# A change to a kernel

A Trainium2 kernel in raw Bass. Each change is traced through the code before it is run; then its result is given, and at the end why.

## The inputs

From the reference program:

~~~python
kernel_name = 'mk_decoder_postln_d2_seqx_r4_038e91'
~~~

The reference program's inputs, by name, type and shape:

~~~text
x: float32 [32, 256, 256]
ctx_1024: float32 [32, 77, 256]
mask_BxS2_ik0: int32 [32, 77]
L0_attn_Wq: float32 [256, 256]
L0_attn_bq: float32 [256]
L0_attn_Wk: float32 [256, 256]
L0_attn_bk: float32 [256]
L0_attn_Wv: float32 [256, 256]
L0_attn_bv: float32 [256]
L0_attn_Wo: float32 [256, 256]
L0_attn_bo: float32 [256]
L0_xattn_w_q: float32 [256, 256]
L0_xattn_w_kv: float32 [256, 512]
L0_xattn_w_proj: float32 [256, 256]
L0_xattn_b_proj: float32 [256]
L0_xattn_g_x: float32 [256]
L0_xattn_b_x: float32 [256]
L0_xattn_g_kv: float32 [256]
L0_xattn_b_kv: float32 [256]
L0_ffn_attn_mask: bool [1024, 1024]
L0_ffn_Wg: float32 [256, 16]
L0_ffn_Wq: float32 [16, 256, 64]
L0_ffn_bq: float32 [16, 64]
L0_ffn_Wkv: float32 [16, 256, 128]
L0_ffn_bkv: float32 [16, 128]
L0_ffn_Wo: float32 [16, 64, 256]
L0_ffn_bo: float32 [256]
L0_ffn_ln_g: float32 [256]
L0_ffn_ln_b: float32 [256]
L1_attn_g: float32 [256]
L1_attn_W_in: float32 [1024, 256]
L1_attn_W_out: float32 [256, 512]
L1_attn_conv_w: float32 [512, 4]
L1_attn_conv_b: float32 [512]
L1_attn_W_x: float32 [33, 512]
L1_attn_W_dt: float32 [512, 1]
L1_attn_b_dt: float32 [512]
L1_attn_A_log: float32 [512, 16]
L1_attn_D: float32 [512]
L1_xattn_Wq: float32 [256, 256]
L1_xattn_bq: float32 [256]
L1_xattn_Wk: float32 [256, 256]
L1_xattn_bk: float32 [256]
L1_xattn_Wv: float32 [256, 256]
L1_xattn_bv: float32 [256]
L1_xattn_Wo: float32 [256, 256]
L1_xattn_bo: float32 [256]
L1_ffn_w_gate: float32 [1024, 256]
L1_ffn_w_up: float32 [1024, 256]
L1_ffn_w_down: float32 [256, 1024]
~~~

## The kernel

This version passes the check below. Parts that the changes do not touch are left out, as marked.

~~~python
import concourse.bass as bass
from concourse import mybir
from contextlib import ExitStack
fp32 = mybir.dt.float32
bf16 = mybir.dt.bfloat16
i32 = mybir.dt.int32
ALU = mybir.AluOpType
ACT = mybir.ActivationFunctionType
AX = mybir.AxisListType
P = 128
B = 32
S = 256
D = 256
T = S // P
C = D // P
# ... lines 16 to 29 left out
    def sb(self, name, shape, dt=fp32):
        return self.ctx.enter_context(self.nc.sbuf_tensor(f"{self.name}_{name}", shape, dt))
    def ps(self, name, shape, dt=fp32):
        return self.ctx.enter_context(self.nc.psum_tensor(f"{self.name}_{name}", shape, dt))
    def sem(self, name):
        return self.nc.alloc_semaphore(name=f"{self.name}_{name}")
    def block(self):
        return self.ctx.enter_context(self.nc.Block())
class Chain:
    def __init__(self, eng, sem, per_turn):
        self.eng, self.sem, self.per_turn, self.done, self.turn = eng, sem, per_turn, 0, None
    def begin(self, turn):
        assert self.turn is None
        self.base, self.turn, self.n = self.done, turn, 0
    def end(self, turns):
        assert self.n == self.per_turn, (self.n, self.per_turn)
        self.done, self.turn = self.base + turns * self.per_turn, None
    def mark(self, ins):
        ins.then_inc(self.sem, 1)
        if self.turn is None:
            self.done += 1
        else:
            self.n += 1
    def wait(self):
        if self.turn is None:
            self.eng.wait_ge(self.sem, self.done)
        else:
            self.eng.wait_ge(self.sem, self.turn * self.per_turn + (self.base + self.n))
    def __call__(self, ins):
        self.mark(ins)
        self.wait()
def in_turns(eng, step, turns, per, around, link=None):
# ... lines 62 to 87 left out
        link(v.scalar_tensor_tensor(out=rest[:, :] if k == 1 else out[:, :], in0=parts[:, k, :],
                                    scalar=pick[:, k:k + 1], in1=rest[:, :], op0=ALU.mult, op1=ALU.add))
# ... lines 90 to 92 left out
        self.ident = st.sb("ident", [P, P])
# ... lines 94 to 105 left out
def linear_attention(nc, x_in, x_out, wqT, bq, wkvT, bkv, woT, bo, ident_d, blocks_d):
    PER = 4
# ... lines 108 to 112 left out
    with Stage(nc, "la") as st:
        sb, ps, sem = st.sb, st.ps, st.sem
        ident = sb("ident", [P, P])
# ... lines 116 to 148 left out
        w_loaded = sem("w_loaded")
        x_loaded = [sem(f"x_loaded{b}") for b in range(PER)]
        y_stored = [sem(f"y_stored{p}") for p in range(2)]
        xT_made, xT_copied = sem("xT_made"), sem("xT_copied")
# ... lines 153 to 157 left out
        proj_made, res_added = sem("proj_made"), sem("res_added")
        var_ready, rstd_ready, y_ready = sem("var_ready"), sem("rstd_ready"), sem("y_ready")
        dve_chain, pool_chain = sem("dve_chain"), sem("pool_chain")
        block = st.block()
        loads = ((ident[:, :], ident_d), (blocks[:, :], blocks_d),
                 (wq[:, :, :], wqT.rearrange("(c p) f -> p c f", p=P)),
                 (wkv[:, :, :], wkvT.rearrange("(c p) f -> p c f", p=P)),
                 (wo[:, :, :], woT.rearrange("(c p) f -> p c f", p=P)),
                 (bq_c[:, :], bq),
                 (bkv_r[:, :], bkv.partition_broadcast(P)),
# ... lines 168 to 304 left out
        def _(dve):
# ... lines 306 to 309 left out
            def residual(j, b):
                p = b % 2
                dve.wait_ge(proj_made, number(j, b) + 1)
                dve.wait_ge(biased, number(j, b) + 1)
                dve.tensor_tensor(r[:, p], pY[:, :, :], x[:, b], ALU.add).then_inc(res_added, 1)
                dve.wait_ge(res_added, number(j, b) + 1)
                for t in range(T):
                    last = dve.bn_stats(stats[:, p, t, :], r[:, p, t, :])
                link(last)
                dve.memset(spacer[:, :], 0.0)
                for t in range(T):
                    last = dve.bn_aggr(mv[:, p, t, :], stats[:, p, t, :])
                last.then_inc(var_ready, 1)
# ... lines 323 to 360 left out
def cross_attention(nc, name, x_in, x_out, ctx_d, wq_d, wkv_d, wo_d, bo_d, ident_d, heads_d,
# ... lines 362 to 370 left out
    with Stage(nc, name) as st:
        sb, ps, sem = st.sb, st.ps, st.sem
        ident = sb("ident", [P, P])
# ... lines 374 to 434 left out
        w_loaded, setup_done = sem("w_loaded"), sem("setup_done")
        x_loaded = [sem(f"x_loaded{b}") for b in range(4)]
        c_loaded = [sem(f"c_loaded{b}") for b in range(4)]
        y_stored = [sem(f"y_stored{p}") for p in range(2)]
        n_var, n_rstd_ready, n_ready = sem("n_var"), sem("n_rstd_ready"), sem("n_ready")
        xT_made, xT_copied, cT_made, cT_copied = sem("xT_made"), sem("xT_copied"), sem("cT_made"), sem("cT_copied")
# ... lines 441 to 448 left out
        oT_made, oT_ready, proj_made, res_added = sem("oT_made"), sem("oT_ready"), sem("proj_made"), sem("res_added")
        var_ready, rstd_ready, y_ready = sem("var_ready"), sem("rstd_ready"), sem("y_ready")
# ... lines 451 to 455 left out
        loads = [(ident[:, :], ident_d), (head_of[:, :], heads_d),
# ... lines 457 to 464 left out
        def batches(eng, batch, link=None):
# ... lines 466 to 472 left out
        def _(sp):
            for dst, src in loads:
                sp.dma_start(dst, src).then_inc(w_loaded, 16)
            def load_x(b, at):
                sp.dma_start(x[:, b], batch_tiles(x_in, at)).then_inc(x_loaded[b], 16)
# ... lines 478 to 651 left out
        def _(act):
# ... lines 653 to 723 left out
            def norm_apply(j, b):
# ... lines 725 to 728 left out
                act.activation(cn[:, p, :], cx[:, b, :], ACT.Identity, bias=n_shift[0:CTX, p, T:T + 1],
                               scale=n_rstd[0:CTX, p, T:T + 1]).then_inc(n_ready, 1)
# ... lines 731 to 826 left out
        def _(dve):
# ... lines 828 to 871 left out
            def residual(j, b):
                p = b % 2
                dve.wait_ge(proj_made, number(j, b) + 1)
                dve.wait_ge(bias_added, number(j, b) + 1)
                if not (type(j) is int and j == 0 and b < 2):
                    dve.wait_ge(y_ready, number(j, b) - 1)
                link(dve.tensor_tensor(r[:, p], pG[0][:, :].rearrange("p (t d) -> p t d", t=T), x[:, b], ALU.add))
                dve.sem_inc(res_added, 1)
            def moments(j, b):
                p = b % 2
                for t in range(T):
                    last = dve.bn_stats(stats[:, p, t, :], r[:, p, t, :])
                link(last)
                dve.memset(spacer[:, :], 0.0)
                for t in range(T):
                    last = dve.bn_aggr(mv[:, p, t, :], stats[:, p, t, :])
                last.then_inc(var_ready, 1)
# ... lines 889 to 912 left out
def cross_attention_in_halves(nc, name, x_in, x_out, ctx_d, wq_d, wkv_d, wo_d, bo_d, ident_d, heads_d,
# ... lines 914 to 923 left out
    with Stage(nc, name) as st:
        sb, ps, sem = st.sb, st.ps, st.sem
        ident = sb("ident", [P, P])
# ... lines 927 to 989 left out
        w_loaded, setup_done = sem("w_loaded"), sem("setup_done")
        x_loaded = [sem(f"x_loaded{b}") for b in range(4)]
        c_loaded = [sem(f"c_loaded{b}") for b in range(4)]
        y_stored = [sem(f"y_stored{p}") for p in range(2)]
        n_var, n_rstd_ready, n_ready = sem("n_var"), sem("n_rstd_ready"), sem("n_ready")
        xT_made, xT_copied, cT_made, cT_copied = sem("xT_made"), sem("xT_copied"), sem("cT_made"), sem("cT_copied")
# ... lines 996 to 1004 left out
        oT_made, oT_ready, proj_made, res_added = sem("oT_made"), sem("oT_ready"), sem("proj_made"), sem("res_added")
        var_ready, rstd_ready, y_ready = sem("var_ready"), sem("rstd_ready"), sem("y_ready")
# ... lines 1007 to 1011 left out
        loads = [(ident[:, :], ident_d), (head_of[:, :], heads_d),
# ... lines 1013 to 1020 left out
        def batches(eng, batch, link=None):
# ... lines 1022 to 1028 left out
        def _(sp):
            for dst, src in loads:
                sp.dma_start(dst, src).then_inc(w_loaded, 16)
            def load_x(b, at):
                sp.dma_start(x[:, b], batch_tiles(x_in, at)).then_inc(x_loaded[b], 16)
# ... lines 1034 to 1216 left out
        def _(act):
# ... lines 1218 to 1289 left out
            def norm_apply(j, b):
# ... lines 1291 to 1294 left out
                act.activation(cn[:, p, :], cx[:, b, :], ACT.Identity, bias=n_shift[0:CTX, p, T:T + 1],
                               scale=n_rstd[0:CTX, p, T:T + 1]).then_inc(n_ready, 1)
# ... lines 1297 to 1395 left out
        def _(dve):
# ... lines 1397 to 1446 left out
            def residual(j, b):
                p = b % 2
                dve.wait_ge(proj_made, number(j, b) + 1)
                dve.wait_ge(bias_added, number(j, b) + 1)
                if not (type(j) is int and j == 0 and b < 2):
                    dve.wait_ge(y_ready, number(j, b) - 1)
                link(dve.tensor_tensor(r[:, p], pG[0][:, :].rearrange("p (t d) -> p t d", t=T), x[:, b], ALU.add))
                dve.sem_inc(res_added, 1)
            def moments(j, b):
                p = b % 2
                for t in range(T):
                    last = dve.bn_stats(stats[:, p, t, :], r[:, p, t, :])
                link(last)
                dve.memset(spacer[:, :], 0.0)
                for t in range(T):
                    last = dve.bn_aggr(mv[:, p, t, :], stats[:, p, t, :])
                last.then_inc(var_ready, 1)
# ... lines 1464 to 1493 left out
def expert_attention(nc, x_in, x_out, wg_d, wq_d, wkv_d, wo_d, bqkv_d, bo_d, ln_d, ident_d, iota_d, posmask_d,
# ... lines 1495 to 1499 left out
    WS = 4
    PER = 7
# ... lines 1502 to 1506 left out
    with Stage(nc, "ea") as outer:
        ident = outer.sb("ident", [P, P])
# ... lines 1509 to 1521 left out
        w_loaded = [outer.sem(f"w_loaded{q}") for q in range(WS)]
# ... lines 1523 to 1539 left out
        with Stage(nc, "route") as st:
# ... lines 1541 to 1563 left out
            x_loaded = [sem(f"x_loaded{g}") for g in range(NG)]
# ... lines 1565 to 1567 left out
            sel_ready, slots_made, slots_copied, chain = sem("sel_ready"), sem("slots_made"), sem("slots_copied"), sem("chain")
            block = st.block()
            loads = [(ident[:, :], ident_d), (wg[:, :, :], wg_d.rearrange("(c p) e -> p c e", p=P)),
# ... lines 1571 to 1695 left out
        with Stage(nc, "expert") as st:
# ... lines 1697 to 1713 left out
            out_made, out_copied, chain = sem("out_made"), sem("out_copied"), sem("chain")
# ... lines 1715 to 1846 left out
        with Stage(nc, "scatter") as st:
# ... lines 1848 to 1864 left out
            py = [ps(f"py{k}", [P, 2, D]) for k in range(2)]
            y_stored = sem("y_stored")
            slots_ready, turn_made, turn_copied, y_made = sem("slots_ready"), sem("turn_made"), sem("turn_copied"), sem("y_made")
            res_added, biased, var_ready = sem("res_added"), sem("biased"), sem("var_ready")
            rstd_ready, shift_ready = sem("rstd_ready"), sem("shift_ready")
            z_ready, scaled, r2_added, y_ready = sem("z_ready"), sem("scaled"), sem("r2_added"), sem("y_ready")
            chain, pool_chain = sem("chain"), sem("pool_chain")
# ... lines 1872 to 1909 left out
            def _(act):
# ... lines 1911 to 1919 left out
                def normalise(out, src, n, which, ready):
                    for t in range(2):
                        at = 2 * which + t
                        last = act.activation(out[:, t, :], src[:, t, :], ACT.Identity, bias=shift[:, n % 2, at:at + 1],
                                              scale=rstd[:, n % 2, at:at + 1])
# ... lines 1925 to 1964 left out
            def _(dve):
                def moments(src, n, which):
                    for t in range(2):
                        last = dve.bn_stats(stats[:, which, t, :], src[:, t, :])
                    link(last)
                    dve.memset(spacer[:, :], 0.0)
                    for t in range(2):
                        last = dve.bn_aggr(mv[:, n % 2, 2 * which + t, :], stats[:, which, t, :])
                    return last
                def first(k):
                    dve.wait_ge(y_made, k + 1)
                    at_least(dve, z_ready, k - R + 1)
                    dve.tensor_tensor(r[:, k % R], py[k % 2][:, :, :], pair_tiles(k), ALU.add).then_inc(res_added, 1)
                def second(k):
                    dve.wait_ge(scaled, k + 1)
# ... lines 1980 to 1984 left out
                for k in range(BUNDLES + 1):
# ... lines 1986 to 1989 left out
                    if k < NU:
                        dve.wait_ge(res_added, k + 1)
# ... lines 1992 to 2000 left out
                    if k < BUNDLES:
                        last.then_inc(var_ready, 1)
def mamba(nc, x_in, x_out, ct_dram, g_d, win_d, wout_d, conv_d, wx_d, dtp_d, alog_d, ident_d):
    DI = wout_d.shape[0]
    IC = DI // P
    N = alog_d.shape[2]
    GB = 2
    NG = B // GB
    TT = GB * T
    GS = GB * S
# ... lines 2011 to 2014 left out
    with Stage(nc, "ma") as st:
        sb, ps, sem = st.sb, st.ps, st.sem
        ident = sb("ident", [P, P])
        twice = sb("twice", [P, P])
        skip = sb("skip", [P, IC, P])
        gain = sb("gain", [P, C])
        win = sb("win", [P, C, 2 * DI])
        wout = sb("wout", [P, IC, D])
        wx = sb("wx", [P, IC, 2 * N + 1])
        wx_cols = sb("wx_cols", [P, IC, 2 * N + 1])
        ones = sb("ones", [1, P])
        conv = sb("conv", [P, IC, 5])
        dtp = sb("dtp", [P, 3, IC])
        A = sb("A", [P, IC, N])
# ... lines 2029 to 2039 left out
        xnT = sb("xnT", [P, C, GS])
        xc = sb("xc", [P, 2, IC, GS])
        sz = sb("sz", [P, 2, TT, DI])
        dt = sb("dt", [P, 2, IC, GS])
        b_t = sb("b_t", [P, 2, TT, N])
        ct = sb("ct", [P, GS])
# ... lines 2046 to 2048 left out
        uT = sb("uT", [P, 2, TT, DI])
        bu = sb("bu", [P, 2, TT, DI])
# ... lines 2051 to 2054 left out
        gT = sb("gT", [P, TT, DI])
# ... lines 2056 to 2060 left out
        rstd = sb("rstd", [P, TT])
        y = sb("y", [P, TT, D])
# ... lines 2063 to 2069 stand in the diff
        tap_ready = sem("tap_ready")
        xT_made, xT_copied, in_made, conv_done = sem("xT_made"), sem("xT_copied"), sem("in_made"), sem("conv_done")
        z_made, z_copied, silu_done, sz_ready = sem("z_made"), sem("z_copied"), sem("silu_done"), sem("sz_ready")
# ... lines 2073 to 2078 left out
        a_ready, scanned, multiplied = sem("a_ready"), sem("scanned"), sem("multiplied")
        summed, gated, yv_made, yv_copied, out_made = sem("summed"), sem("gated"), sem("yv_made"), sem("yv_copied"), sem("out_made")
# ... lines 2081 to 2090 stand in the diff
            return sum(n for k, n in table.items() if k <= s)
        def groups(eng, group, link=None, turns=NG // 2 - 1):
# ... lines 2093 to 2107 left out
        def _(sp):
            def load_x(g):
                sp.dma_start(x[:, :, :], xf_in[g]).then_inc(x_loaded, 16)
            def load_xr(g):
                sp.dma_start(xr[:, :, :], xf_in[g]).then_inc(xr_loaded, 16)
# ... lines 2113 to 2116 left out
            def store_c(g, par):
                sp.wait_ge(ct_copied, g + 1)
                sp.dma_start(ct_dram[par], ct[0:2 * N + 1, :]).then_inc(ct_stored, 16)
            def store_y(g, half):
                sp.wait_ge(y_ready, 2 * g + (half + 1))
                sp.dma_start(xf_out[g][:, 2 * half:2 * half + 2, :], y[:, 2 * half:2 * half + 2, :]).then_inc(y_stored, 16)
            def group(g, par, first, last):
                for s in range(N):
                    if s == 1 and not last and not (type(g) is int and g + 2 >= NG):
                        sp.wait_ge(xT_made, 2 * g + 4)
                        load_x(g + 2)
# ... lines 2128 to 2136 left out
                    sp.wait_ge(multiplied, K * g + (IC * s + 12))
                    if s + 4 < N:
# ... lines 2139 to 2149 stand in the diff
            for s in range(4):
                load_c(0, 0, s)
# ... lines 2152 to 2154 left out
            sp.wait_ge(y_stored, 16 * (2 * NG + 2))
        @block.tensor
        def _(pe):
            def turn_x(n, c):
                if c == 0:
                    pe.wait_ge(rdiag_ready, n + 1)
                if not (type(n) is int and n == 0):
                    pe.wait_ge(z_copied if c else uT_copied, 4 * n)
                for t in range(TT):
                    last = pe.matmul(pm[c][:, t * P:(t + 1) * P], x[:, t, c * P:(c + 1) * P], rdiag[:, t, :],
                                     start=True, stop=True)
                last.then_inc(xT_made, 1)
            def project_x(n, f, c):
                if c == 0:
                    if f > 0:
                        pe.wait_ge(conv_done, IC * n + f)
                    else:
                        pe.wait_ge(xT_copied, 2 * n + 2)
                last = pe.matmul(pm[0][:, :], win[:, c, f * P:(f + 1) * P], xnT[:, c, :], start=(c == 0), stop=(c == C - 1))
                if c == C - 1:
                    last.then_inc(in_made, 1)
            def project_z(n, t, c, first):
# ... lines 2177 to 2184 stand in the diff
                        pe.wait_ge(y_ready, 2 * n - 2)
                last = pe.matmul(pm[1][:, :], xnT[:, c, t * P:(t + 1) * P], win[:, c, DI:2 * DI], start=(c == 0), stop=(c == C - 1))
                if c == C - 1:
                    last.then_inc(z_made, 1)
            def parameters(n, par, c):
                if c == 0:
                    pe.wait_ge(silu_done, n + 1)
                last = pe.matmul(pm[0][0:2 * N + 1, :], wx[:, c, :], xc[:, par, c, :], start=(c == 0), stop=(c == IC - 1))
                if c == IC - 1:
                    last.then_inc(ct_made, 1)
            def spread_l(n):
                pe.wait_ge(ct_copied, n + 1)
                pe.matmul(pm[0][:, :], ones[:, :], ct[0:1, :], start=True, stop=True).then_inc(l_made, 1)
            def turn_b(n):
                pe.wait_ge(l_used, 2 * n + 2)
                for t in range(TT):
                    last = pe.transpose(pm[0][:, t * P:(t + 1) * P], ct[:, t * P:(t + 1) * P], ident[:, :])
# ... lines 2202 to 2234 left out
            def turn_gated(g, t, prep):
                if t == 0:
                    pe.wait_ge(gated, TT * g + 2 * TT)
                    if prep:
                        pe.wait_ge(xT_copied, 2 * g + 6)
                    elif prep is False:
                        pe.wait_ge(z_copied, TT * g + 2 * TT)
# ... lines 2242 to 2246 left out
            def project_out(g, t, piece):
                if t == 0 and piece == 0:
                    pe.wait_ge(yv_copied, TT * g + TT)
                    pe.wait_ge(xr_loaded, 16 * g + 16)
                if t == 2 and piece == 0:
                    pe.wait_ge(y_ready, 2 * g + 1)
# ... lines 2253 to 2266 left out
            def group(g, par, first, last):
                n, prep = g + 1, not last
                done = 0
                for s in range(N):
                    for c in range(IC):
# ... lines 2272 to 2282 left out
                        if 1 <= s < 1 + IC and c == 3 and prep:
                            for k in range(C):
                                project_x(n, s - 1, k)
# ... lines 2286 to 2297 left out
                        if (s, c) in Z and prep:
# ... lines 2299 to 2313 stand in the diff
            turn_b(0)
# ... lines 2315 to 2319 left out
            pe.wait_ge(y_ready, 2 * NG - 2)
# ... lines 2321 to 2324 left out
                    project_out(NG - 1, t, piece)
# ... lines 2326 to 2336 stand in the diff
                    act.activation(square[:, t, :], x[:, t, :], ACT.Square, accum_out=ssq[:, t:t + 1]).then_inc(ssq_ready, 1)
# ... lines 2338 to 2346 stand in the diff
            def silu_z(g, par):
                act.wait_ge(z_copied, TT * g + TT)
                act.activation(sz[:, par], sz[:, par], ACT.Silu).then_inc(sz_ready, 1)
            def copy_parameters(n):
                act.wait_ge(ct_made, n + 1)
                act.wait_ge(ct_stored, 16 * n + 16)
                act.activation(ct[0:2 * N + 1, :], pm[0][0:2 * N + 1, :], ACT.Copy).then_inc(ct_copied, 1)
            def copy_b(n, par):
                act.wait_ge(b_made, n + 1)
                act.activation(b_t[:, par], pm[0][:, :].rearrange("p (t k) -> p t k", t=TT)[:, :, 1:N + 1], ACT.Copy).then_inc(b_copied, 1)
            def step_size(n, par, half):
                if half == 0:
                    act.wait_ge(l_made, n + 1)
                    if not (type(n) is int and n == 0):
# ... lines 2361 to 2365 left out
            def step_exp(n, half):
                act.wait_ge(l_used, 2 * n + (half + 1))
                act.activation(av[:, 2 * half:2 * half + 2, :], av[:, 2 * half:2 * half + 2, :], ACT.Exp, scale=-1.0).then_inc(w_ready, 1)
# ... lines 2369 to 2371 left out
            def copy_uT(n, par, c):
                act.wait_ge(uT_made, IC * n + (c + 1))
                act.activation(uT[:, par, :, c * P:(c + 1) * P], pm[0][:, :].rearrange("p (t d) -> p t d", t=TT),
                               ACT.Copy).then_inc(uT_copied, 1)
            def copy_gated(g, t):
                act.wait_ge(yv_made, TT * g + (t + 1))
                act.activation(yv[:, :, t * P:(t + 1) * P], pm[1][:, :].rearrange("p (c t) -> p c t", c=IC),
                               ACT.Copy).then_inc(yv_copied, 1)
# ... lines 2380 to 2387 left out
            def decay(g, par, s):
                for c in range(IC):
# ... lines 2390 to 2392 left out
                    act.activation(a[:, s % 2, c, :].rearrange("p (b t) -> p b t", b=GB)[:, :, 1:S],
                                   dt[:, par, c, :].rearrange("p (b t) -> p b t", b=GB)[:, :, 1:S],
                                   ACT.Exp, scale=A[:, c, s:s + 1]).then_inc(a_ready, 1)
            SQUARES = {2: (0, 1), 3: (2,), 4: (3,)}
            def group(g, par, first, last):
                n, prep, np_ = g + 1, not last, 1 - par
                ahead = not (type(g) is int and g + 2 >= NG)
                for s in range(N):
# ... lines 2401 to 2441 left out
                    if s == 9 and prep:
                        step_exp(n, 1)
                    if s == 10 and prep:
                        step_log(n, 0)
                    if s == 13 and prep:
# ... lines 2447 to 2474 stand in the diff
            groups(act, group, turns=NG // 2 - 2)
# ... lines 2476 to 2478 left out
        def _(pool):
            link = Chain(pool, pool_chain, 2 * (2 + 2))
# ... lines 2481 to 2484 left out
            def rms_diagonal(n):
                link.wait()
                if not (type(n) is int and n == 0):
# ... lines 2488 to 2496 left out
            def scale_tile(g, par, s):
# ... lines 2498 to 2501 left out
                pool.tensor_tensor(bu[:, s % 2, t, :], uT[:, par, t, :],
                                   b_t[:, par, t, s:s + 1].broadcast_to([P, DI]), ALU.mult).then_inc(pool_tile_ready, 1)
# ... lines 2504 to 2506 left out
            def rstd_of(g, half):
                k = slice(2 * half, 2 * half + 2)
                pool.wait_ge(var_ready, 2 * g + (half + 1))
# ... lines 2510 to 2512 left out
            def group(g, par, first, last):
                n, prep = g + 1, not last
                ahead = not (type(g) is int and g + 2 >= NG)
# ... lines 2516 to 2528 left out
            pool.memset(eps6[:, :], 1e-6 * D)
# ... lines 2530 to 2536 stand in the diff
            rms_diagonal(0)
# ... lines 2538 to 2543 left out
                rstd_of(NG - 1, half)
# ... lines 2545 to 2553 stand in the diff
                    link.wait()
                last = dve.scalar_tensor_tensor(out=out[:, :, k:S], in0=src[:, :, 0:S - k], scalar=conv[:, f, 3 - k:4 - k],
                                                in1=out[:, :, k:S], op0=ALU.mult, op1=ALU.add)
                if k < 3:
                    link.mark(last)
                else:
                    last.then_inc(conv_done, 1)
# ... lines 2561 to 2574 left out
            def step_input(n, par, c):
                dve.wait_ge(dt_ready, IC * n + (c + 1))
                dve.tensor_tensor(u[:, c, :], dt[:, par, c, :], xc[:, par, c, :], ALU.mult).then_inc(u_ready, 1)
# ... lines 2578 to 2591 left out
            def gate(g, par, t):
# ... lines 2593 to 2595 left out
                dve.tensor_tensor(gT[:, t, :], py[:, t, :], sz[:, par, t, :], ALU.mult).then_inc(gated, 1)
# ... lines 2597 to 2602 left out
            def y_var(g, half):
# ... lines 2604 to 2607 left out
                last.then_inc(var_ready, 1)
            def finish(g, t):
                if t % 2 == 0:
                    dve.wait_ge(rstd_ready, 2 * g + (t // 2 + 1))
                    dve.wait_ge(y_stored, 32 * g + 16 * (t // 2 + 1))
                last = dve.tensor_scalar(y[:, t, :], pm[1][:, (t % 2) * D:(t % 2 + 1) * D], mv[:, t, 0:1], rstd[:, t:t + 1],
                                         ALU.subtract, ALU.mult)
                if t % 2 == 1:
                    last.then_inc(y_ready, 1)
# ... lines 2617 to 2619 left out
            def group(g, par, first, last):
                n, prep, ahead = g + 1, not last, not (type(g) is int and g + 2 >= NG)
                for s in range(N):
                    for c in range(IC):
# ... lines 2624 to 2626 left out
                        if 2 <= s < 2 + IC and c in (1, 2) and prep:
                            for k in ((1,), (2, 3))[c - 1]:
                                convolve(n, 1 - par, s - 2, k)
# ... lines 2630 to 2641 left out
                        if prep and (s, c) in INPUTS:
                            step_input(n, 1 - par, INPUTS[s, c])
# ... lines 2644 to 2655 stand in the diff
                last = dve.tensor_scalar(skip[:, c, :], ident[:, :], dtp[:, 2, c:c + 1], None, ALU.mult)
            link(last)
            dve.sem_inc(setup_done, 1)
            dve.sem_inc(bu_turned, 2 * IC)
            dve.sem_inc(scanned, 8)
# ... lines 2661 to 2667 stand in the diff
                lost_part(0, half)
                for c in (2 * half, 2 * half + 1):
# ... lines 2670 to 2681 left out
def bit_ffn(nc, x_in, x_out, weights_ahead):
    ident, wgu_f, wd_f, wsum, I = (weights_ahead.ident, weights_ahead.wgu_f, weights_ahead.wd_f, weights_ahead.wsum,
                                   weights_ahead.I)
    IC = I // P
    ROUND = 12582912.0
    FLOOR = 1e-5
    NT = 2 * B
    XB = 8
    BT = 2 * XB
    with Stage(nc, "ff") as st:
        sb, ps, sem = st.sb, st.ps, st.sem
# ... lines 2693 to 2712 left out
        hunit = sb("hunit", [P, 4])
        hscale = sb("hscale", [P, 4])
# ... lines 2715 to 2720 stand in the diff
        veps = sb("veps", [P, 4])
        rstd = sb("rstd", [P, 4])
        y = sb("y", [P, 2, T, D])
        pgate, pup = ps("pgate", [P, I]), ps("pup", [P, I])
        px, ph, pd = ps("px", [P, T, C, P]), ps("ph", [P, IC, P]), ps("pd", [P, 512])
        ones_ready, wtotal_made, wmean_ready, w_ready = sem("ones_ready"), sem("wtotal_made"), sem("wmean_ready"), sem("w_ready")
        x_loaded = [sem(f"x_loaded{b}") for b in range(XB)]
        y_stored = [sem(f"y_stored{p}") for p in range(2)]
        xs_ready, fgu_ready, xr_ready, w_clipped = sem("xs_ready"), sem("fgu_ready"), sem("xr_ready"), sem("w_clipped")
# ... lines 2730 to 2736 stand in the diff
        AROUND = (-2, -1, 0, 1, 2, 3, 4)
        def lead(slot, *slots):
            for n in slots:
                slot(n % 2, *[divmod(n + d, BT) if n + d >= 0 else None for d in AROUND])
        def tiles(eng, slot, link=None):
            def step(*around):
                slot((around[2][1]) % 2, *around)
            in_turns(eng, step, TURNS, BT, AROUND, link)
            for n in (NT, NT + 1):
                slot(n % 2, *[divmod(n + d, BT) if n + d < NT else None for d in AROUND])
        def count(tile):
            j, k = tile
            return BT * j + (k + 1)
# ... lines 2750 to 2756 left out
        def _(sp):
            for b in range(XB):
                sp.dma_start(x[:, b], batch_tiles(x_in, b)).then_inc(x_loaded[b], 16)
            for p in range(2):
                sp.sem_inc(y_stored[p], 16)
            def store(j, b):
                sp.wait_ge(y_ready, BT * j + (2 * (b + 1) + 4))
                sp.dma_start(batch_tiles(x_out, XB * j + b), y[:, b % 2]).then_inc(y_stored[b % 2], 16)
            with sp.Fori(0, TURNS - 1) as j:
                for b in range(XB):
                    store(j, b)
                    sp.dma_start(x[:, b], batch_tiles(x_in, XB * j + (b + XB))).then_inc(x_loaded[b], 16)
            for b in range(XB):
                store(TURNS - 1, b)
            for p in range(2):
                sp.wait_ge(y_stored[p], 16 * (B // 2 + 1))
        @block.tensor
        def _(pe):
            def is_first(tile):
                return type(tile[0]) is int and tile == (0, 0)
# ... lines 2777 to 2783 left out
                                         wgu[:, m, c, half * 512:(half + 1) * 512], start=(c == 0), stop=(c == C - 1))
                last.then_inc(done, 1)
# ... lines 2786 to 2792 stand in the diff
                    last = pe.matmul(pd[:, 0:D], hT[:, k % 2, c, :], wd[:, c, :], start=(c == 0), stop=(c == IC - 1))
                last.then_inc(down_made, 1)
# ... lines 2795 to 2800 left out
            def turn_h(tile):
                k = tile[1]
                pe.wait_ge(hr_ready, count(tile))
# ... lines 2804 to 2806 left out
            def slot(odd, n_2, n_1, n, n1, n2, n3, n4):
                if n1 is not None:
                    if not odd or n1[1] % 2 == 0:
                        pe.wait_ge(xT_copied, batch_count(n1))
                    pe.wait_ge(g_ready, count(n1))
# ... lines 2812 to 2814 left out
                if n1 is not None:
                    pe.wait_ge(h_ready, count(n1))
# ... lines 2817 to 2822 left out
            pe.matmul(pd[:, 0:3], ones[:, :], wsum[:, :], start=True, stop=True).then_inc(wtotal_made, 1)
# ... lines 2824 to 2827 left out
        def _(act):
            def gate(tile):
                k = tile[1]
                if k % 2 == 0:
# ... lines 2832 to 2837 stand in the diff
                act.activation(hr[:, k % 2], h[:, k % 2], ACT.Copy, scale=hscale[:, k % 4:k % 4 + 1],
                               bias=ROUND).then_inc(hr_ready, 1)
            def scale_x(tile):
# ... lines 2841 to 2843 left out
                for t in range(T):
                    last = act.activation(xr[:, t], x[:, m % XB, t], ACT.Copy, scale=xscale[:, m % 4, t:t + 1], bias=ROUND)
                last.then_inc(xr_ready, 1)
            def copy_h(tile):
                k = tile[1]
                act.wait_ge(hT_made, count(tile))
                act.activation(hT[:, k % 2], ph[:, :, :], ACT.Copy, bias=-ROUND).then_inc(hT_copied, 1)
            def copy_x(tile):
                k = tile[1]
                act.wait_ge(xT_made, batch_count(tile))
                act.activation(xT[:, k // 2 % 2], px[:, :, :, :], ACT.Copy, bias=-ROUND).then_inc(xT_copied, 1)
# ... lines 2855 to 2860 stand in the diff
                    scale_h(n)
# ... lines 2862 to 2865 left out
            def weight(m):
                w, q = weights[m]
                act.wait_ge(w_clipped, m + 1)
# ... lines 2869 to 2874 stand in the diff
            lead(slot, -1)
# ... lines 2876 to 2878 left out
        def _(pool):
# ... lines 2880 to 2884 left out
            def factor_d(tile):
# ... lines 2886 to 2891 stand in the diff
                pool.wait_ge(var_ready, count(tile))
                if k % 2 == 0:
                    pool.wait_ge(y_stored[b % 2], 16 * (XB // 2) * j + 16 * (b // 2 + 1))
                link(pool.tensor_tensor(veps[:, q:q + 1], mv[:, q, 1:2], eps[:, :], ALU.add))
                link(pool.tensor_tensor(rstd[:, q:q + 1], veps[:, q:q + 1], minus_half[:, :], ALU.pow))
                pool.tensor_tensor(pool_spacer[:, :], eps[:, :], eps[:, :], ALU.add)
# ... lines 2898 to 2903 stand in the diff
                    finish(n_2)
                if not odd and n4 is not None:
                    factors_x(n4)
# ... lines 2907 to 2912 stand in the diff
        @block.vector
        def _(dve):
            def unit_and_scale(unit, scale, top):
                link(dve.tensor_scalar(unit, top, FLOOR, 1.0 / 127.0, ALU.max, ALU.mult))
                return dve.reciprocal(scale, unit)
            def top_x(tile):
                j, k = tile
                m = k // 2
                dve.wait_ge(x_loaded[m], 16 * j + 16)
                link(dve.tensor_reduce(xtop[:, m % 4], x[:, m], AX.X, ALU.max, apply_absolute_value=True))
                unit_and_scale(xunit[:, m % 4], xscale[:, m % 4], xtop[:, m % 4]).then_inc(xs_ready, 1)
            def hidden(tile):
                k = tile[1]
                q = k % 4
                dve.wait_ge(g_ready, count(tile) + 1)
                dve.wait_ge(up_made, count(tile))
                link(dve.scalar_tensor_tensor(out=h[:, k % 2], in0=pup[:, :], scalar=fgu[:, k // 2 % 4, k % 2, 1:2], in1=g[:, k % 2],
                                              op0=ALU.mult, op1=ALU.mult))
# ... lines 2931 to 2945 stand in the diff
            def slot(odd, n_2, n_1, n, n1, n2, n3, n4):
# ... lines 2947 to 2956 stand in the diff
                dve.tensor_scalar(w, w, ROUND - 1.0, ROUND + 1.0, ALU.max, ALU.min).then_inc(w_clipped, 1)
            dve.memset(ones[:, :], 1.0).then_inc(ones_ready, 1)
            dve.wait_ge(wtotal_made, 1)
            link(dve.tensor_scalar(wmean[:, :], pd[:, 0:3], 1.0 / (I * D), FLOOR, ALU.mult, ALU.max))
# ... lines 2961 to 2968 stand in the diff
            lead(slot, -2, -1)
            weight(2)
# ... lines 2971 to 3003 left out
    src = {name: _np.asarray(a) for name, a in inputs.items()}
# ... lines 3005 to 3053 left out
~~~

## The check

Each version is built for the chip and then run in the instruction-level simulator with its race detector on. The run must end, and the outputs must be finite and agree with the reference within bounds. A version can fail by a data race, a semaphore race, a deadlock, NaN or inf, wrong values, a read of memory that it has not written, or a refusal by the build. The simulator fills memory that was never written with NaN and refuses most reads of bytes that still belong to an earlier tile.

## Change 1, to the kernel above

~~~diff
--- before.py
+++ after.py
@@ -2063,7 +2063,7 @@
         py = ps("py", [P, TT, DI])
         pbu = [ps(f"pbu{k}", [P, GS]) for k in range(2)]
         pm = [ps(f"pm{k}", [P, GS]) for k in range(2)]
-        w_loaded, x_loaded, xr_loaded, y_stored = sem("w_loaded"), sem("x_loaded"), sem("xr_loaded"), sem("y_stored")
+        first_loaded, win_loaded, late_loaded, x_loaded, xr_loaded, y_stored = sem("first_loaded"), sem("win_loaded"), sem("late_loaded"), sem("x_loaded"), sem("xr_loaded"), sem("y_stored")
         ct_stored = sem("ct_stored")
         c_loaded = [sem(f"c_loaded{k}") for k in range(4)]
         setup_done, ssq_ready, rdiag_ready = sem("setup_done"), sem("ssq_ready"), sem("rdiag_ready")
@@ -2081,10 +2081,12 @@
         var_ready, rstd_ready, y_ready = sem("var_ready"), sem("rstd_ready"), sem("y_ready")
         act_chain, dve_chain, pool_chain = sem("act_chain"), sem("dve_chain"), sem("pool_chain")
         block = st.block()
-        loads = [(ident[:, :], ident_d), (gain[:, :], g_d), (win[:, :, :], win_d.rearrange("(c p) f -> p c f", p=P)),
-                 (wout[:, :, :], wout_d.rearrange("(c p) f -> p c f", p=P)),
-                 (wx_cols[:, :, :], wx_d.rearrange("(c p) f -> p c f", p=P)),
-                 (conv[:, :, :], conv_d), (dtp[:, :, :], dtp_d), (A[:, :, :], alog_d)]
+        first_loads = [(ident[:, :], ident_d), (A[:, :, :], alog_d), (gain[:, :], g_d)]
+        late_loads = [(conv[:, :, :], conv_d), (dtp[:, :, :], dtp_d),
+                      (wx_cols[:, :, :], wx_d.rearrange("(c p) f -> p c f", p=P)),
+                      (wout[:, :, :], wout_d.rearrange("(c p) f -> p c f", p=P))]
+        first_x = [pm[0], pbu[0], pbu[1], py[:, 0, :]]
+        first_z = [pm[1], py[:, 1, :], py[:, 2, :], py[:, 3, :]]
         DVE_TILES = {1: 1, 7: 2, 8: 1, 9: 1, 10: 1, 15: 1}
         POOL_TILES = {2: 1, 3: 1, 4: 1, 5: 1, 6: 1, 9: 1, 10: 1, 11: 1}
         def tiles_until(table, s):
@@ -2139,11 +2141,14 @@
                         load_c(g, par, s + 4)
                     elif not last:
                         load_c(g + 1, 1 - par, s + 4 - N)
-            for dst, src in loads:
-                sp.dma_start(dst, src).then_inc(w_loaded, 16)
+            load_x(0)
+            for dst, src in first_loads:
+                sp.dma_start(dst, src).then_inc(first_loaded, 16)
+            sp.dma_start(win[:, :, :], win_d.rearrange("(c p) f -> p c f", p=P)).then_inc(win_loaded, 16)
+            for dst, src in late_loads:
+                sp.dma_start(dst, src).then_inc(late_loaded, 16)
             sp.sem_inc(y_stored, 32)
             sp.sem_inc(ct_stored, 16)
-            load_x(0)
             sp.wait_ge(xT_made, 2)
             load_x(1)
             store_c(0, 0)
@@ -2177,8 +2182,6 @@
                 if c == 0:
                     if t > 0:
                         pe.wait_ge(z_copied, TT * n + t)
-                    elif type(n) is int and n == 0:
-                        pe.wait_ge(xT_copied, 2)
                     elif first:
                         pe.wait_ge(z_copied, TT * n)
                     else:
@@ -2299,15 +2302,20 @@
                             project_z(n, *Z[s, c], first)
                         if (s, c) in U and prep:
                             turn_u(n, U[s, c])
-            pe.wait_ge(w_loaded, 16 * len(loads))
-            pe.wait_ge(setup_done, 1)
             for c in range(C):
                 turn_x(0, c)
+            pe.wait_ge(xT_copied, 2)
+            pe.wait_ge(win_loaded, 16)
             for f in range(IC):
                 for c in range(C):
-                    project_x(0, f, c)
+                    last = pe.matmul(first_x[f][:, :], win[:, c, f * P:(f + 1) * P], xnT[:, c, :], start=(c == 0), stop=(c == C - 1))
+                last.then_inc(in_made, 1)
+            for t in range(TT):
                 for c in range(C):
-                    project_z(0, f, c, True)
+                    last = pe.matmul(first_z[t][:, :], xnT[:, c, t * P:(t + 1) * P], win[:, c, DI:2 * DI], start=(c == 0), stop=(c == C - 1))
+                last.then_inc(z_made, 1)
+            pe.wait_ge(setup_done, 2)
+            pe.wait_ge(late_loaded, 16 * len(late_loads))
             for c in range(IC):
                 parameters(0, 0, c)
             spread_l(0)
@@ -2326,11 +2334,11 @@
         @block.scalar
         def _(act):
             link = Chain(act, act_chain, 0)
-            def copy_z(n, par, t):
+            def copy_z(n, par, t, src=pm[1]):
                 if t == 0 and not (type(n) is int and n < 2):
                     act.wait_ge(gated, TT * n)
                 act.wait_ge(z_made, TT * n + (t + 1))
-                act.activation(sz[:, par, t, :], pm[1][:, :], ACT.Copy).then_inc(z_copied, 1)
+                act.activation(sz[:, par, t, :], src[:, :], ACT.Copy).then_inc(z_copied, 1)
             def squares(n, tiles):
                 act.wait_ge(x_loaded, 16 * n + 16)
                 for t in tiles:
@@ -2338,9 +2346,9 @@
             def copy_xT(n, c):
                 act.wait_ge(xT_made, 2 * n + (c + 1))
                 act.activation(xnT[:, c, :], pm[c][:, :], ACT.Copy, scale=gain[:, c:c + 1]).then_inc(xT_copied, 1)
-            def first_tap(n, par, f):
+            def first_tap(n, par, f, src=pm[0]):
                 act.wait_ge(in_made, IC * n + (f + 1))
-                act.activation(xc[:, par, f, :], pm[0][:, :], ACT.Identity, bias=conv[:, f, 4:5], scale=conv[:, f, 3:4]).then_inc(tap_ready, 1)
+                act.activation(xc[:, par, f, :], src[:, :], ACT.Identity, bias=conv[:, f, 4:5], scale=conv[:, f, 3:4]).then_inc(tap_ready, 1)
             def silu_x(n, par):
                 act.wait_ge(conv_done, IC * n + IC)
                 act.activation(xc[:, par], xc[:, par], ACT.Silu).then_inc(silu_done, 1)
@@ -2447,28 +2455,31 @@
                         copy_z(n, np_, 1)
                     if s == 14 and prep:
                         copy_uT(n, np_, 1)
-            act.wait_ge(w_loaded, 16 * len(loads))
             act.preload_act_table_set("natural_log_exp_and_others")
+            act.wait_ge(first_loaded, 16 * len(first_loads))
             link(act.activation(A[:, :, :], A[:, :, :], ACT.Exp))
             link(act.activation(A[:, :, :], A[:, :, :], ACT.Copy, scale=-1.0))
             squares(0, range(TT))
             act.wait_ge(setup_done, 1)
             for c in range(C):
                 copy_xT(0, c)
-            for t in range(TT):
-                first_tap(0, 0, t)
-                copy_z(0, 0, t)
-            squares(1, range(TT))
+            act.wait_ge(late_loaded, 16 * len(late_loads))
+            for f in range(IC):
+                first_tap(0, 0, f, first_x[f])
+            for t in range(2):
+                copy_z(0, 0, t, first_z[t])
             silu_x(0, 0)
+            for t in range(2, TT):
+                copy_z(0, 0, t, first_z[t])
             act.preload_act_table_set("natural_log_exp_and_others")
             copy_parameters(0)
             for half in range(2):
                 step_size(0, 0, half)
+                step_exp(0, half)
             copy_b(0, 0)
             for half in range(2):
-                step_exp(0, half)
-            for half in range(2):
                 step_log(0, half)
+            squares(1, range(TT))
             for c in range(IC):
                 copy_uT(0, 0, c)
             scale_b(0, 0, 0)
@@ -2530,7 +2541,7 @@
             pool.memset(eps5[:, :], LN_EPS)
             pool.memset(ones[:, :], 1.0)
             link(pool.memset(minus_half[:, :], -0.5))
-            pool.wait_ge(w_loaded, 16 * len(loads))
+            pool.wait_ge(first_loaded, 16 * len(first_loads))
             pool.sem_inc(multiplied, 2 * IC)
             pool.sem_inc(summed, 2 * IC)
             rms_of(0)
@@ -2545,9 +2556,9 @@
         @block.vector
         def _(dve):
             link = Chain(dve, dve_chain, 2 * (2 + 2 * IC + 2))
-            def convolve(n, par, f, k):
+            def convolve(n, par, f, k, bank=pm[0]):
                 out = xc[:, par, f, :].rearrange("p (b t) -> p b t", b=GB)
-                src = pm[0][:, :].rearrange("p (b t) -> p b t", b=GB)
+                src = bank[:, :].rearrange("p (b t) -> p b t", b=GB)
                 if k == 1:
                     dve.wait_ge(tap_ready, IC * n + (f + 1))
                 else:
@@ -2644,12 +2655,13 @@
                         scan(g, s, c)
                         if c < DVE_TILES.get(s + 1, 0):
                             scale_tile(g, par, s + 1, c)
+            dve.memset(ct[:, :], 0.0)
             for p in range(2):
-                dve.memset(a[:, p], 0.0)
-            dve.memset(ct[:, :], 0.0)
-            dve.wait_ge(w_loaded, 16 * len(loads))
+                dve.memset(a[:, p, :, :].rearrange("p c (b t) -> p c b t", b=GB)[:, :, :, 0:1], 0.0)
+            dve.wait_ge(first_loaded, 16 * len(first_loads))
+            dve.tensor_scalar(gain[:, :], gain[:, :], float(D) ** 0.5, None, ALU.mult).then_inc(setup_done, 1)
             dve.tensor_scalar(twice[:, :], ident[:, :], 2.0, None, ALU.mult)
-            link(dve.tensor_scalar(gain[:, :], gain[:, :], float(D) ** 0.5, None, ALU.mult))
+            dve.wait_ge(late_loaded, 16 * len(late_loads))
             dve.tensor_copy(wx[:, :, 0:1], wx_cols[:, :, 2 * N:2 * N + 1])
             dve.tensor_copy(wx[:, :, 1:2 * N + 1], wx_cols[:, :, 0:2 * N])
             for c in range(IC):
@@ -2661,7 +2673,7 @@
             dve.sem_inc(gated, TT)
             for f in range(IC):
                 for k in range(1, 4):
-                    convolve(0, 0, f, k)
+                    convolve(0, 0, f, k, first_x[f])
             for half in range(2):
                 one_plus(0, half)
             for half in range(2):
@@ -2715,6 +2727,7 @@
         fd = sb("fd", [P, 4])
         hr = sb("hr", [P, 2, I])
         hT = sb("hT", [P, 2, IC, P], bf16)
+        scaled = sb("scaled", [P, 2, D])
         r = sb("r", [P, 4, D])
         stats = sb("stats", [P, 4, 6])
         mv = sb("mv", [P, 4, 2])
@@ -2730,7 +2743,7 @@
         xT_made, xT_copied = sem("xT_made"), sem("xT_copied")
         gate_made, up_made, g_ready, h_ready, hs_ready = sem("gate_made"), sem("up_made"), sem("g_ready"), sem("h_ready"), sem("hs_ready")
         fd_ready, hr_ready, hT_made, hT_copied = sem("fd_ready"), sem("hr_ready"), sem("hT_made"), sem("hT_copied")
-        down_made, res_added, var_ready, y_ready = sem("down_made"), sem("res_added"), sem("var_ready"), sem("y_ready")
+        down_made, d_scaled, r_ready, var_ready, y_ready = sem("down_made"), sem("d_scaled"), sem("r_ready"), sem("var_ready"), sem("y_ready")
         chain, pool_chain = sem("chain"), sem("pool_chain")
         block = st.block()
         TURNS = NT // BT
@@ -2786,7 +2799,7 @@
             def down(tile):
                 k = tile[1]
                 pe.wait_ge(hT_copied, count(tile))
-                pe.wait_ge(res_added, count(tile))
+                pe.wait_ge(d_scaled, count(tile))
                 if is_first(tile):
                     pe.wait_ge(w_ready, 3)
                 for c in range(IC):
@@ -2832,6 +2845,12 @@
                     act.wait_ge(fgu_ready, batch_count(tile))
                 act.wait_ge(gate_made, count(tile))
                 act.activation(g[:, k % 2], pgate[:, :], ACT.Silu, scale=fgu[:, k // 2 % 4, k % 2, 0:1]).then_inc(g_ready, 1)
+            def scale_down(tile):
+                k = tile[1]
+                act.wait_ge(down_made, count(tile))
+                act.wait_ge(fd_ready, count(tile))
+                act.wait_ge(r_ready, count(tile))
+                act.activation(scaled[:, k % 2], pd[:, 0:D], ACT.Copy, scale=fd[:, k % 4:k % 4 + 1]).then_inc(d_scaled, 1)
             def scale_h(tile):
                 k = tile[1]
                 act.wait_ge(hs_ready, count(tile))
@@ -2855,6 +2874,8 @@
             def slot(odd, n_2, n_1, n, n1, n2, n3, n4):
                 if n1 is not None:
                     gate(n1)
+                if n_2 is not None:
+                    scale_down(n_2)
                 if odd and n3 is not None:
                     scale_x(n3)
                 if n is not None:
@@ -2869,6 +2890,7 @@
                 act.activation(q, w, ACT.Copy, bias=-ROUND).then_inc(w_ready, 1)
             act.activation(warm[:, :], wsum[:, 0:1], ACT.Silu)
             act.sem_inc(g_ready, 1)
+            act.sem_inc(d_scaled, 1)
             weight(0)
             lead(slot, -4, -3, -2)
             weight(1)
@@ -2886,6 +2908,10 @@
                 k = tile[1] % 4
                 pool.wait_ge(hs_ready, count(tile))
                 pool.tensor_tensor(fd[:, k:k + 1], hunit[:, k:k + 1], wmean[:, 2:3], ALU.mult).then_inc(fd_ready, 1)
+            def residual(tile):
+                k = tile[1]
+                pool.wait_ge(d_scaled, count(tile) + 1)
+                pool.tensor_tensor(r[:, k % 4, :], scaled[:, k % 2], x[:, k // 2, k % 2, :], ALU.add).then_inc(r_ready, 1)
             def finish(tile):
                 j, k = tile
                 q, b = k % 4, k // 2
@@ -2898,6 +2924,8 @@
                 pool.tensor_scalar(y[:, b % 2, k % 2, :], r[:, q, :], mv[:, q, 0:1], rstd[:, q:q + 1],
                                    ALU.subtract, ALU.mult).then_inc(y_ready, 1)
             def slot(odd, n_2, n_1, n, n1, n2, n3, n4):
+                if n_2 is not None:
+                    residual(n_2)
                 if n is not None:
                     factor_d(n)
                 if n_2 is not None:
@@ -2907,6 +2935,7 @@
             link = Chain(pool, pool_chain, 2 * BT)
             pool.memset(eps[:, :], LN_EPS)
             link(pool.memset(minus_half[:, :], -0.5))
+            pool.sem_inc(r_ready, 2)
             pool.wait_ge(wmean_ready, 1)
             lead(slot, -4, -3, -2, -1)
             tiles(pool, slot, link)
@@ -2931,15 +2960,9 @@
                 dve.sem_inc(h_ready, 1)
                 link(dve.tensor_reduce(htop[:, q:q + 1], h[:, k % 2], AX.X, ALU.max, apply_absolute_value=True))
                 unit_and_scale(hunit[:, q:q + 1], hscale[:, q:q + 1], htop[:, q:q + 1]).then_inc(hs_ready, 1)
-            def residual(tile):
-                j, k = tile
-                q = k % 4
-                dve.wait_ge(down_made, count(tile))
-                dve.wait_ge(fd_ready, count(tile))
-                dve.wait_ge(y_ready, count(tile))
-                link(dve.scalar_tensor_tensor(out=r[:, q, :], in0=pd[:, 0:D], scalar=fd[:, q:q + 1],
-                                              in1=x[:, k // 2, k % 2, :], op0=ALU.mult, op1=ALU.add))
-                dve.sem_inc(res_added, 1)
+            def moments(tile):
+                q = tile[1] % 4
+                dve.wait_ge(r_ready, count(tile) + 2)
                 link(dve.bn_stats(stats[:, q, :], r[:, q, :]))
                 dve.memset(spacer[:, :], 0.0)
                 dve.bn_aggr(mv[:, q, :], stats[:, q, :]).then_inc(var_ready, 1)
@@ -2947,10 +2970,10 @@
                 if n is not None:
                     hidden(n)
                 if n_2 is not None:
-                    residual(n_2)
+                    moments(n_2)
                 if not odd and n4 is not None:
                     top_x(n4)
-            link = Chain(dve, chain, 6 * BT)
+            link = Chain(dve, chain, 5 * BT)
             def weight(m):
                 w, _ = weights[m]
                 link(dve.tensor_scalar(w, w, wscale[:, m:m + 1], ROUND, ALU.mult, ALU.add))
@@ -2961,8 +2984,6 @@
             dve.sem_inc(wmean_ready, 1)
             link(dve.reciprocal(wscale[:, :], wmean[:, :]))
             dve.sem_inc(h_ready, 1)
-            dve.sem_inc(res_added, 1)
-            dve.sem_inc(y_ready, 4)
             weight(0)
             lead(slot, -4, -3)
             weight(1)
~~~

### Trace

1. Hunks in order.
   - mamba: `w_loaded` splits into `first_loaded`, `win_loaded`, `late_loaded`; the lists are reordered; `first_x`/`first_z` name eight PSUM regions.
   - SP issues `load_x(0)` first. PE loses the n == 0 branch of `project_z`; its prologue writes eight banks.
   - ACT: `copy_z` and `first_tap` take a source; the prologue is reordered and `squares(1)` moves later.
   - Pool waits `first_loaded`. DVE: `convolve` takes a bank, `a` is cleared in one column, `setup_done` rises twice.
   - bit_ffn: `scaled` is added; `res_added` gives way to `d_scaled` and `r_ready`; the residual moves from DVE to ACT plus Pool; the DVE chain goes from 6 to 5 per tile; `dve.sem_inc(res_added, 1)` and `dve.sem_inc(y_ready, 4)` go.

2. Loads. Could a weight be read early? PE reads `win` after `win_loaded` 16 (one DMA). ACT reads A after `first_loaded` 48 (three DMAs), and `conv` and `dtp` after `late_loaded` 64 (four). DVE reads `gain` and `ident` after 48, and `conv`, `wx_cols`, `dtp` after 64. PE waits `setup_done` 2 and `late_loaded` 64 before `parameters`. Every wait uses the full total, so no partial count passes for a landed buffer.

3. `setup_done`. Can ACT's wait for 1 be met before `gain` is scaled? The first increment rides on the gain `tensor_scalar`; the `sem_inc` comes later, behind `link(last)` on the same queue. The Trainium skill's PSUM page calls the VectorE queue strict FIFO, so the scaled gain comes first.

4. PE prologue banks. `py` is `[P, TT, DI]` with TT = 4 and 512 fp32 per row, so `py[:, t, :]` is one bank; with pbu and pm the eight targets are distinct. pm[0] and pm[1] hold the transposed x until `pe.wait_ge(xT_copied, 2)`. When is pm[0] rewritten? `parameters` waits `silu_done` 1, which follows `conv_done` 4, so all four `first_x` banks are drained. py rows 1 to 3 are read by `copy_z`, issued before `copy_parameters`; PE passes `ct_copied` in `spread_l` before any later use. Matmul zero regions are per bank, so no group clears another's bits.

5. Removed PE waits on `w_loaded` and `setup_done` before `turn_x`. It reads x and rdiag; `rdiag_ready` follows Pool, which follows `ssq_ready`, which follows ACT's `x_loaded`. That chain covers both operands.

6. `a` memset. `[:, :, :, 0:1]` of "p c (b t)" clears t = 0 for both b; `decay` writes `1:S`. Every column `scan` reads is still written.

7. ACT order. Does `step_exp(0, 0)` before the second `step_size` stall? It waits `l_used` 1. Previously `copy_b` preceded both `step_exp` calls, and `b_made` needs `l_used` 2, so the step sizes alone raised it. The lines that raise it are left out; nothing printed shows a cycle. `squares(1)` still waits `x_loaded` 32 itself.

8. bit_ffn, new counters, tile index i, count = i + 1. `d_scaled` starts at 1 and is i + 2 after `scale_down(i)`. `down(i)` waits i + 1, meaning pd was drained for i - 1. `residual(i)` waits i + 2, its own tile. `r_ready` starts at 2 and is i + 3 after `residual(i)`. `scale_down(i)` waits i + 1, meaning residual i - 2 has left `scaled[:, i % 2]`. `moments(i)` waits i + 3. All agree for i = 0, 1 and 63.
   Pool reads only SBUF (`scaled`, `x`) and ACT reads pd, legal for both. The first use of pd by `down` also waits `w_ready` 3, which follows the read of the column sums through `wscale`.

9. `mv` and `r` reuse. The removed `dve.wait_ge(y_ready, count(tile))` guarded slot q against finish i - 4. `residual(i)` is issued on Pool after `finish(i - 1)`, whose `link` waits are on Pool instructions later than `finish(i - 4)` and so cover it, and `moments(i)` waits for `residual(i)`, so that hazard closes. The DVE chain falls by one link per tile (`hidden` 4, `moments` 1) plus `top_x`'s two per two tiles: formerly 2 + 2 + 2 in links, now 5 × BT; the one removed link matches 6 to 5.

10. `y_ready`. The initial `dve.sem_inc(y_ready, 4)` is gone; who still counts on those 4? The DVE wait that used them went too. SP's store, untouched by the diff, reads: `sp.wait_ge(y_ready, BT * j + (2 * (b + 1) + 4))`. For j = 0, b = 0 this is 6. Before, 4 plus the two tiles of batch 0 made 6. Now only `finish` raises `y_ready`, one per tile, so 6 needs tiles 0 to 5. Pool's added `sem_inc` is on `r_ready`, and no added line raises `y_ready`.

11. Can Pool reach tile 5? `finish` for an even k waits `pool.wait_ge(y_stored[b % 2], 16 * (XB // 2) * j + 16 * (b // 2 + 1))`.
    - k = 0, b = 0: `y_stored[0]` ≥ 16, met by SP's initial 16.
    - k = 2, b = 1: `y_stored[1]` ≥ 16, met likewise.
    - k = 4, b = 2: `y_stored[0]` ≥ 32, which needs the store of batch 0.
    That store waits `y_ready` ≥ 6, but tiles 0 to 3 have raised it only to 4. Pool waits for SP and SP waits for Pool.

12. Could a left-out line supply the missing 4? In the passing version the last store (j = 3, b = 7) waits 48 + 16 + 4 = 68, and 4 + 64 tiles is exactly 68. A further hidden increment would have let stores run ahead of `finish` there. The total is now 64, so even without the `y_stored` cycle the last stores could never issue.

13. Ranking. The mamba prologue and the new `d_scaled`/`r_ready` handoffs close on their printed lines. The lost initial 4 of `y_ready` is certain on every schedule: in bit_ffn, Pool would stop at `finish` of tile 4 and SP at the first store, after which the remaining engines would run dry. A deadlock is forecast.

Verdict before the run: it deadlocks (chance of passing: 3 in 100).

### Result

The version deadlocked.

~~~text
DeadlockException: Deadlock detected!
simulate(): machine quiescent with 55 timeline(s) still parked — deadlock:
  core 0 I-24692: parked on SemWait { wait: SyncWait { sync_type: semaphore, id: 123, ant_name: Some("ff_h_ready"), wait_mode: sem_ge_imm, wait_value: Some(10), wait_reg: None }, receive_overhead_ns: 29 }
  core 0 I-26
~~~

## Why change 1 failed

Another version passed the same check. Against the failing version:

~~~diff
--- before.py
+++ after.py
@@ -2773,7 +2773,7 @@
             for p in range(2):
                 sp.sem_inc(y_stored[p], 16)
             def store(j, b):
-                sp.wait_ge(y_ready, BT * j + (2 * (b + 1) + 4))
+                sp.wait_ge(y_ready, BT * j + 2 * (b + 1))
                 sp.dma_start(batch_tiles(x_out, XB * j + b), y[:, b % 2]).then_inc(y_stored[b % 2], 16)
             with sp.Fori(0, TURNS - 1) as j:
                 for b in range(XB):
~~~

The change deletes `dve.sem_inc(y_ready, 4)` from bit_ffn's DVE prologue but leaves SP's `sp.wait_ge(y_ready, BT * j + (2 * (b + 1) + 4))`, whose `+ 4` counted it. Now only Pool's `finish` raises `y_ready`, once per tile.

The first store, of batch 0, waits for 6. Tiles 0 to 3 raise the semaphore to 4. `finish` of tile 4 (b = 2) first waits `y_stored[0]` ≥ 16 * (2 // 2 + 1) = 32: SP's initial 16 plus the 16 of that same store. SP waits for Pool, Pool for SP.

Pool stops in the slot whose n_2 is tile 4, with n = 6. `factor_d(6)` comes before that `finish`, `residual(5)` after it. So `r_ready` stays at 7, `moments(5)` needs 8, and DVE never reaches `hidden(8)`. `h_ready` is 1 from the prologue plus one for each of tiles 0 to 7, that is 9. The message's park on `ff_h_ready` at 10 fits PE's `pe.wait_ge(h_ready, count(n1))` for tile 9; that mapping is likely, since the message names no engine.

The repair makes the wait `BT * j + 2 * (b + 1)`: 2 for the first store, 64 for the last. It is a cure. The waits and counts are the program's own, so a chip would hang too (not run).

The trace in hindsight. The forecast was right. Steps 10 and 11 decided it: the store's 6 against the 4 that tiles 0 to 3 give, and the 32 that `finish` of tile 4 needs. Step 12's 68 and 64 recount correctly.

Step 9 is false in "one per tile (`hidden` 4, `moments` 1)". `hidden` links three times (the product, the `tensor_reduce`, and one in `unit_and_scale`), `moments` once, and `top_x` two per batch, one per tile: 3 + 1 + 1 = 5, which matches `5 * BT`. Its "formerly 2 + 2 + 2" is really 3 + 2 + 1.

Step 7 rested on left-out lines for who raises `l_used`. The version that passed differs from the failing one only in SP's store wait in bit_ffn, so the reordered mamba prologue does not stall.

To carry over. When a change removes an initial semaphore increment along with the wait it served, find every other wait on that semaphore, on every engine, and check whether its constant still includes the removed amount.
